# A change to a kernel

A Trainium2 kernel in Tile for eight cores. Each change is traced through the code before it is run; then its result is given, and at the end why.

## The inputs

From the reference program:

~~~python
kernel_name = 'mk_adj_resnorm_d1_adj_r2_fb7ef5'
~~~

The reference program's inputs, by name, type and shape, before any split over the cores:

~~~text
x: bfloat16 [128, 128, 384]
adj: bfloat16 [128, 128, 128]
L0_gnn_Wl: bfloat16 [2, 384, 384]
L0_gnn_bl: bfloat16 [2, 384]
L0_gnn_Ws: bfloat16 [2, 384, 384]
L0_gnn_bs: bfloat16 [2, 384]
L0_gnn_Wr: bfloat16 [2, 384, 384]
L0_gnn_br: bfloat16 [2, 384]
L0_gnn_ln_w: bfloat16 [2, 384]
L0_gnn_ln_b: bfloat16 [2, 384]
~~~

## The kernel

This version passes the check below.

~~~python
import math
import concourse.bass as bass
import concourse.tile as tile
from concourse import mybir
from concourse.kernels.custom_comms.operand import get_peer_info
from concourse.libnrt import PhysicalAddress, logical_to_physical_core_id
AF = mybir.ActivationFunctionType
ALU = mybir.AluOpType
AX = mybir.AxisListType
F32 = mybir.dt.float32
BF16 = mybir.dt.bfloat16
NB = 16
G = 4
NG = NB // G
P = 128
D = 384
C = 3
L = 2
def input_shard_spec():
    return {
        "x": (("core_a", "core_b", "hbm"), None, None),
        "adj": (("core_a", "core_b", "hbm"), None, None),
    }
ORDER = [(0, 0), (1, 0), (2, 0), (0, 1), (3, 0), (1, 1), (2, 1), (3, 1)]
NU = len(ORDER)
PIECES = [(0, 0, 4), (1, 0, 2), (1, 2, 2), (2, 0, 2), (2, 2, 2), (3, 0, 2), (3, 2, 2)]
KAPPA = 2.0 ** -16
ALPHA = KAPPA / math.sqrt(D * 1e-12)
def kernel(tc, ins, outs):
    nc = tc.nc
    x, adj = ins["x"], ins["adj"]
    out = outs[0]
    inv_t = 1.0 / math.sqrt(float(D))
    inv_sqrt_d = 1.0 / math.sqrt(float(D))
    ET = mybir.EngineType
    with (
        tc.sbuf_pool(name="const", bufs=1) as const,
        tc.sbuf_pool(name="work", bufs=2) as work,
        tc.psum_pool(name="pt", bufs=2) as pt,
        tc.psum_pool(name="pu", bufs=2) as pu,
        tc.psum_pool(name="ph", bufs=2) as ph,
        tc.psum_pool(name="pc", bufs=2) as pc,
    ):
        xs = [const.tile([P, G, D], BF16, name=f"x{g}") for g in range(NG)]
        adjs = [const.tile([P, G, P], BF16, name=f"adj{g}") for g in range(NG)]
        biasr = const.tile([P, L, 3, D], BF16, name="biasr")
        bcols = const.tile([P, 3, L, C], BF16, name="bcols")
        gcol_b = const.tile([P, C], BF16, name="gcol_b")
        bcol_b = const.tile([P, C], BF16, name="bcol_b")
        g2 = const.tile([P, D], BF16, name="g2")
        b2 = const.tile([P, D], BF16, name="b2")
        xg = x[:, :, :].rearrange("(b g) i d -> g i b d", g=NG)
        ag = adj[:, :, :].rearrange("(b g) i j -> g i b j", g=NG)
        W = [ins["L0_gnn_W" + t] for t in "lsr"]
        Bv = [ins["L0_gnn_b" + t] for t in "lsr"]
        wraw = {}
        def big():
            return work.tile([P, G * D], BF16, name="big", bufs=6)
        def load_w(l, t, eng):
            wraw[l, t] = big()[:, :C * D].rearrange("p (c d) -> p c d", c=C)
            eng.dma_start(out=wraw[l, t], in_=W[t][l].rearrange("(c p) d -> p c d", p=P))
        def load_bias(l):
            for t in range(3):
                nc.sync.dma_start(
                    out=biasr[:, l, t, :], in_=Bv[t][l, :].unsqueeze(0).broadcast_to([P, D])
                )
        nc.sync.dma_start(out=xs[0][:, 0:2], in_=xg[0][:, 0:2])
        nc.sync.dma_start(out=xs[0][:, 2:4], in_=xg[0][:, 2:4])
        for t in (0, 2, 1):
            load_w(0, t, nc.scalar)
        nc.sync.dma_start(out=adjs[0][:], in_=ag[0])
        for t in range(3):
            nc.sync.dma_start(out=bcols[:, t], in_=Bv[t][:, :].rearrange("l (c p) -> p l c", p=P))
        load_bias(0)
        nc.sync.dma_start(out=xs[1][:], in_=xg[1])
        nc.sync.dma_start(out=adjs[1][:], in_=ag[1])
        for t in (0, 2, 1):
            load_w(1, t, nc.sync)
        load_bias(1)
        nc.sync.dma_start(out=xs[2][:], in_=xg[2])
        nc.sync.dma_start(out=adjs[2][:], in_=ag[2])
        nc.sync.dma_start(out=gcol_b[:], in_=ins["L0_gnn_ln_w"][0, :].rearrange("(c p) -> p c", p=P))
        nc.sync.dma_start(out=bcol_b[:], in_=ins["L0_gnn_ln_b"][0, :].rearrange("(c p) -> p c", p=P))
        nc.sync.dma_start(out=g2[:], in_=ins["L0_gnn_ln_w"][1, :].unsqueeze(0).broadcast_to([P, D]))
        nc.sync.dma_start(out=b2[:], in_=ins["L0_gnn_ln_b"][1, :].unsqueeze(0).broadcast_to([P, D]))
        nc.sync.dma_start(out=xs[3][:], in_=xg[3])
        nc.sync.dma_start(out=adjs[3][:], in_=ag[3])
        onesb = const.tile([P, P], BF16, name="onesb")
        nc.vector.memset(onesb[:], 1.0)
        ident = const.tile([P, P], BF16, name="ident")
        nc.gpsimd.affine_select(
            out=ident[:], in_=onesb[:], compare_op=ALU.is_equal, fill=0.0,
            base=0, pattern=[[-1, P]], channel_multiplier=1,
        )
        mhalf = const.tile([P, G], F32, name="mhalf")
        nc.vector.memset(mhalf[:], -0.5)
        onef = const.tile([P, 1], F32, name="onef")
        nc.vector.memset(onef[:], 1.0)
        notfirst = const.tile([P, 1], F32, name="notfirst")
        nc.gpsimd.affine_select(
            out=notfirst[:], in_=onef[:], compare_op=ALU.is_gt, fill=0.0,
            base=0, pattern=[[0, 1]], channel_multiplier=1,
        )
        zc = const.tile([P, 2], BF16, name="zc")
        zf = const.tile([P, 2], F32, name="zf")
        nc.vector.memset(zf[:], KAPPA * 1e-10)
        nc.vector.tensor_copy(out=zc[:, 0:1], in_=zf[:, 0:1])
        nc.vector.tensor_copy(out=zf[:, 1:2], in_=zc[:, 0:1])
        nc.vector.tensor_tensor(out=zc[:, 1:2], in0=zf[:, 0:1], in1=zf[:, 1:2], op=ALU.subtract)
        H = [const.tile([P, 2, D + 1], BF16, name=f"H{k}") for k in range(4)]
        for h in H:
            nc.vector.memset(h[:, :, D:D + 1], KAPPA)
        gcol = const.tile([P, C], F32, name="gcol")
        bcol = const.tile([P, C], F32, name="bcol")
        bsum = const.tile([P, L * 3], F32, name="bsum")
        recv = [
            const.tile([P, 7, nb, D], BF16, name=f"recv{k}") for k, (_, _, nb) in enumerate(PIECES)
        ]
        def bias_sums():
            ps = pu.tile([P, G, P], F32, name="u")[:, 0, :L * 3]
            for c in range(C):
                nc.tensor.matmul(
                    ps, lhsT=onesb[:], rhs=bcols[:, :, :, c].rearrange("p t l -> p (t l)"),
                    start=(c == 0), stop=(c == C - 1), skip_group_check=True,
                )
            nc.vector.tensor_scalar(
                out=bsum[:], in0=ps, scalar1=1.0 / D, scalar2=None, op0=ALU.mult
            )
        def prep_bias_dve(l):
            for t in range(3):
                k = t * L + l
                yield nc.vector.tensor_scalar(
                    out=biasr[:, l, t, :], in0=biasr[:, l, t, :],
                    scalar1=bsum[:, k:k + 1], scalar2=ALPHA, op0=ALU.subtract, op1=ALU.mult,
                )
            yield nc.vector.tensor_copy(out=biasr[0:1, l, 0, :], in_=biasr[0:1, l, 1, :])
        wT = [[const.tile([P, C, D], BF16, name=f"wT{l}_{t}") for t in range(3)] for l in range(L)]
        nmean = const.tile([P, L, 3, C], F32, name="nmean")
        wsums = {}
        def weight_sums(l, ts):
            if l not in wsums:
                wsums[l] = pu.tile([P, G, P], F32, name="u")[:, 0, :9].rearrange(
                    "p (t c) -> p t c", t=3
                )
            for t in ts:
                for c in range(C):
                    for ec in range(C):
                        nc.tensor.matmul(
                            wsums[l][:, t, c:c + 1], lhsT=wraw[l, t][:, ec, c * P:(c + 1) * P],
                            rhs=onesb[:, 0:1], start=(ec == 0), stop=(ec == C - 1),
                            skip_group_check=True,
                        )
        def weight_means(l, t0, t1):
            nc.vector.tensor_scalar(
                out=nmean[:, l, t0:t1], in0=wsums[l][:, t0:t1], scalar1=-ALPHA / D, scalar2=None,
                op0=ALU.mult,
            )
        def prep_w(l, t, c, eng):
            ps = pt.tile([P, 8 * P], BF16, name="tr")[:, :D]
            def pe():
                for ec in range(C):
                    nc.tensor.transpose(
                        ps[:, ec * P:(ec + 1) * P], wraw[l, t][:, ec, c * P:(c + 1) * P], ident[:]
                    )
            def sb():
                if eng is nc.scalar:
                    eng.activation(
                        wT[l][t][:, c, :], ps, AF.Identity, scale=ALPHA, bias=nmean[:, l, t, c:c + 1]
                    )
                else:
                    eng.tensor_scalar(
                        out=wT[l][t][:, c, :], in0=ps, scalar1=ALPHA, scalar2=nmean[:, l, t, c:c + 1],
                        op0=ALU.mult, op1=ALU.add,
                    )
            return pe, sb
        adj3 = [const.tile([P, G, 3, P], BF16, name=f"adj3_{g}") for g in range(NG)]
        nts = {}
        class Front:
            def __init__(self, u):
                self.g, self.l = ORDER[u]
            def transposes(self):
                g, l = self.g, self.l
                src = xs[g][:] if l == 0 else nts[g]
                self.tA = pt.tile([P, 8 * P], BF16, name="tr")[:].rearrange("p (k i) -> p k i", k=8)
                for c in range(2):
                    for b in range(G):
                        nc.tensor.transpose(
                            self.tA[:, c * G + b, :], src[:, b, c * P:(c + 1) * P], ident[:]
                        )
                self.tB = pt.tile([P, 8 * P], BF16, name="tr")[:].rearrange("p (k i) -> p k i", k=8)
                for b in range(G):
                    nc.tensor.transpose(self.tB[:, b, :], src[:, b, 2 * P:3 * P], ident[:])
                if l == 0:
                    for b in range(G):
                        nc.tensor.transpose(self.tB[:, G + b, :], adjs[g][:, b, :], ident[:])
            def evacuate(self):
                g, l = self.g, self.l
                self.hT = work.tile([P, C, G, P], BF16, name="hT")
                if l == 0:
                    nc.scalar.copy(self.hT[:, 0:2].rearrange("p c b i -> p (c b) i"), self.tA)
                    nc.scalar.copy(self.hT[:, 2], self.tB[:, :G])
                    at = work.tile([P, G, P], BF16, name="adjT")
                    nc.scalar.copy(at[:], self.tB[:, G:])
                    for t, (op, cm) in enumerate(
                        [(ALU.is_gt, 1), (ALU.is_equal, 1), (ALU.is_gt, -1)]
                    ):
                        nc.gpsimd.affine_select(
                            out=adj3[g][:, :, t, :], in_=at[:], compare_op=op, fill=0.0, base=0,
                            pattern=[[0, G], [-cm, P]], channel_multiplier=cm,
                        )
                else:
                    for c in range(C):
                        ps = self.tA[:, c * G:(c + 1) * G] if c < 2 else self.tB[:, :G]
                        nc.scalar.activation(
                            self.hT[:, c], ps, AF.Relu, scale=gcol[:, c:c + 1], bias=bcol[:, c:c + 1]
                        )
            def scores(self):
                self.u = pu.tile([P, G, P], F32, name="u")
                for b in range(G):
                    for c in range(C):
                        nc.tensor.matmul(
                            self.u[:, b, :], lhsT=self.hT[:, c, b, :], rhs=self.hT[:, c, b, :],
                            start=(b == 0 and c == 0), stop=(c == C - 1), skip_group_check=True,
                        )
            def rowmax(self):
                negm = work.tile([P, G], F32, name="negm")
                nc.vector.tensor_reduce(
                    out=negm[:], in_=self.u[:], axis=AX.X, op=ALU.max, negate=True
                )
                self.dm = work.tile([P, G, P], BF16, name="dm")
                nc.vector.tensor_tensor(
                    out=self.dm[:], in0=ident[:].unsqueeze(1).broadcast_to([P, G, P]),
                    in1=negm[:].unsqueeze(2).broadcast_to([P, G, P]), op=ALU.mult,
                )
            def submax(self):
                nc.tensor.matmul(
                    self.u[:], lhsT=onesb[:], rhs=self.dm[:], start=False, stop=True,
                    skip_group_check=True,
                )
            def exp(self):
                self.et = work.tile([P, G, P], BF16, name="et")
                nc.scalar.activation(self.et[:], self.u[:], AF.Exp, scale=inv_t)
            def mask(self):
                self.dl = work.tile([P, G, 3, P], BF16, name="dl")
                nc.vector.tensor_tensor(
                    out=self.dl[:], in0=self.et[:].unsqueeze(2).broadcast_to([P, G, 3, P]),
                    in1=adj3[self.g][:], op=ALU.mult,
                )
            def diag(self):
                self.dg = pu.tile([P, G, P], F32, name="u")
                nc.tensor.matmul(
                    self.dg[:], lhsT=onesb[:], rhs=self.dl[:, :, 1, :], start=True, stop=True
                )
            def diag_sb(self):
                self.db = work.tile([P, G, P], BF16, name="db")
                nc.scalar.copy(self.db[:], self.dg[:])
            def own_state(self):
                self.hs = work.tile([P, C, G, P], BF16, name="hs")
                nc.vector.tensor_tensor(
                    out=self.hs[:], in0=self.hT[:],
                    in1=self.db[:].unsqueeze(1).broadcast_to([P, C, G, P]), op=ALU.mult,
                )
                nc.vector.tensor_copy(out=self.dl[0:1, :, 0, :], in_=self.db[0:1, :, :])
        fronts = {}
        hps, cps, sss, rr, t2s, ys, sums, sqs = {}, {}, {}, {}, {}, {}, {}, {}
        def unit(s):
            return s // G, s % G, ORDER[s // G][0], ORDER[s // G][1]
        def states(s):
            u, b, g, l = unit(s)
            f = fronts[u]
            for e, t in enumerate((0, 2)):
                hp = ph.tile([P, D], F32, name="hp")
                for c in range(C):
                    nc.tensor.matmul(
                        hp[:], lhsT=f.hT[:, c, b, :], rhs=wT[l][t][:, c, :],
                        start=(c == 0), stop=(c == C - 1),
                    )
                hps[s, e] = hp
        def states_sb(s):
            u, b, g, l = unit(s)
            h = H[s % len(H)]
            nc.vector.scalar_tensor_tensor(
                out=h[:, 0, :D], in0=hps.pop((s, 0))[:], scalar=notfirst[:], in1=biasr[:, l, 0, :],
                op0=ALU.mult, op1=ALU.add,
            )
            nc.vector.tensor_tensor(
                out=h[:, 1, :D], in0=hps.pop((s, 1))[:], in1=biasr[:, l, 2, :], op=ALU.add
            )
        def context(s):
            u, b, g, l = unit(s)
            f, h = fronts[u], H[s % len(H)]
            cp = cps[s] = pc.tile([P, D + 1], F32, name="cp")
            for c in range(C):
                nc.tensor.matmul(
                    cp[:, :D], lhsT=f.hs[:, c, b, :], rhs=wT[l][1][:, c, :],
                    start=(c == 0), stop=False, skip_group_check=True,
                )
            for e, t in enumerate((0, 2)):
                nc.tensor.matmul(
                    cp[:], lhsT=f.dl[:, b, t, :], rhs=h[:, e, :], start=False, stop=False,
                    skip_group_check=True,
                )
            for k in range(2):
                nc.tensor.matmul(
                    cp[:, D:D + 1], lhsT=f.et[:, b, :], rhs=zc[:, k:k + 1], start=False, stop=(k == 1),
                    skip_group_check=True,
                )
        def square(s):
            ss = work.tile([P, 1], F32, name="ss", bufs=4)
            junk = work.tile([P, D + 1], BF16, name="junk1")
            nc.scalar.activation(junk[:], cps[s][:], AF.Square, scale=inv_sqrt_d, accum_out=ss[:])
            r = rr[s] = work.tile([P, 1], F32, name="r", bufs=4)
            nc.gpsimd.tensor_tensor(out=r[:], in0=ss[:], in1=mhalf[:, 0:1], op=ALU.pow)
        def normed1(s):
            u, b, g, l = unit(s)
            if b == 0:
                nts[g] = big()[:].rearrange("p (b d) -> p b d", b=G)
            nc.scalar.activation(
                nts[g][:, b, :], cps.pop(s)[:, :D], AF.Identity, scale=rr.pop(s)[:]
            )
        def normed2(s):
            t0 = work.tile([P, D], BF16, name="t0")
            nc.scalar.activation(t0[:], cps.pop(s)[:, :D], AF.Identity, scale=rr.pop(s)[:])
            t1 = work.tile([P, D], BF16, name="t1")
            nc.gpsimd.tensor_tensor(out=t1[:], in0=t0[:], in1=g2[:], op=ALU.mult)
            t2 = t2s[s] = work.tile([P, D], BF16, name="t2", bufs=3)
            nc.gpsimd.tensor_tensor(out=t2[:], in0=t1[:], in1=b2[:], op=ALU.add)
        def normed2_dve(s):
            t1 = work.tile([P, D], BF16, name="t1")
            nc.vector.scalar_tensor_tensor(
                out=t1[:], in0=cps.pop(s)[:, :D], scalar=rr.pop(s)[:], in1=g2[:],
                op0=ALU.mult, op1=ALU.mult,
            )
            t2 = t2s[s] = work.tile([P, D], BF16, name="t2", bufs=3)
            nc.vector.tensor_tensor(out=t2[:], in0=t1[:], in1=b2[:], op=ALU.add)
        def residual(s):
            u, b, g, l = unit(s)
            if b == 0:
                ys[g] = big()[:].rearrange("p (b d) -> p b d", b=G)
                sums[g] = work.tile([P, G], F32, name="sums")
                sqs[g] = work.tile([P, G], F32, name="sqs")
            nc.vector.scalar_tensor_tensor(
                out=ys[g][:, b, :], in0=t2s.pop(s)[:], scalar=0.0, in1=xs[g][:, b, :],
                op0=ALU.max, op1=ALU.add, accum_out=sums[g][:, b:b + 1],
            )
        def residual_sq(s):
            u, b, g, l = unit(s)
            junk = work.tile([P, D], BF16, name="junk")
            nc.scalar.activation(
                junk[:], ys[g][:, b, :], AF.Square, scale=inv_sqrt_d, accum_out=sqs[g][:, b:b + 1]
            )
        stat = {}
        def stats(k):
            g, b0, nb = PIECES[k]
            sm, sq = sums[g][:, b0:b0 + nb], sqs[g][:, b0:b0 + nb]
            mu = work.tile([P, G], F32, name="mu")[:, :nb]
            v = work.tile([P, G], F32, name="v")[:, :nb]
            rs = work.tile([P, G], F32, name="rs")[:, :nb]
            nc.vector.scalar_tensor_tensor(
                out=v, in0=sm, scalar=-1.0 / (D * D), in1=sm, op0=ALU.mult, op1=ALU.mult
            )
            nc.vector.tensor_tensor(out=v, in0=v, in1=sq, op=ALU.add)
            nc.vector.tensor_scalar(
                out=v, in0=v, scalar1=0.0, scalar2=1e-5, op0=ALU.max, op1=ALU.add
            )
            nc.gpsimd.tensor_tensor(out=rs, in0=v, in1=mhalf[:, :nb], op=ALU.pow)
            nc.vector.tensor_scalar(out=mu, in0=sm, scalar1=1.0 / D, scalar2=None, op0=ALU.mult)
            stat[k] = mu, rs
        def result(k):
            g, b0, nb = PIECES[k]
            mu, rs = stat.pop(k)
            for j in range(nb):
                nc.vector.tensor_scalar(
                    out=xs[g][:, b0 + j, :], in0=ys[g][:, b0 + j, :],
                    scalar1=mu[:, j:j + 1], scalar2=rs[:, j:j + 1],
                    op0=ALU.subtract, op1=ALU.mult,
                )
        o_cols = out[:, :, :].rearrange("(r b g) p f -> g b p r f", r=8, g=NG)
        o_rows = out[:, :, :].rearrange("(k g) p f -> g p k f", g=NG)
        def exchange(cc, k):
            g, b0, nb = PIECES[k]
            nc.sync.dma_start(out=o_rows[g][:, b0:b0 + nb], in_=xs[g][:, b0:b0 + nb])
            for arm in tc.SwitchCoreId([ET.Pool, ET.SP], n=128):
                base = arm.logical - arm.logical % 8
                me = arm.logical % 8
                pa = [
                    PhysicalAddress.from_phys(
                        logical_to_physical_core_id(base + r, arm.node_id_4), node_id=arm.node_id_4
                    )
                    for r in range(8)
                ]
                peers = [get_peer_info(p, pa[0]) for p in pa]
                if me == 0:
                    n = sum(bin(q.peer_dma_mask).count("1") for q in peers[1:])
                    got = recv[k][:]
                    cc.wait_inc(cc.sems[k], n, acquire=[got])
                    if nb == G:
                        nc.sync.dma_start(
                            out=o_rows[g][:, G:], in_=got.rearrange("p r b f -> p (r b) f")
                        )
                    else:
                        for b in range(nb):
                            nc.sync.dma_start(out=o_cols[g][b0 + b][:, 1:], in_=got[:, :, b, :])
                else:
                    q = peers[me]
                    cc.remote_dma(
                        recv[k][:, me - 1], xs[g][:, b0:b0 + nb], remote_sem=cc.sems[k],
                        pid=q.peer_pid, routing_id=q.peer_routing_id,
                        dma_engine_mask=q.peer_dma_mask,
                    )
        NS = NU * G
        plan = {}
        def at(s, phase, fn):
            plan.setdefault((s, phase), []).append(fn)
        for u in range(1, NU):
            f = fronts[u] = Front(u)
            s0 = (u - 1) * G
            if u > 1:
                at(s0 - 1, "pe_y", f.transposes)
                at(s0, "act_front", f.evacuate)
            at(s0 + 1, "pe_x", f.scores)
            at(s0 + 1, "dve_front", f.rowmax)
            at(s0 + 2, "pe_x", f.submax)
            at(s0 + 2, "act_front", f.exp)
            at(s0 + 2, "dve_front", f.mask)
            at(s0 + 3, "pe_x", f.diag)
            at(s0 + 3, "act_front", f.diag_sb)
            at(s0 + 3, "dve_front", f.own_state)
        for s in range(NS):
            u, b, g, l = unit(s)
            at(s + 1, "act_sq", lambda s=s: square(s))
            if l == 0:
                at(s + 1, "act_n", lambda s=s: normed1(s))
            elif s < NS - 2:
                at(s + 1, "act_n", lambda s=s: normed2(s))
                at(s + 2, "dve_fin", lambda s=s: residual(s))
                at(s + 3, "act_first", lambda s=s: residual_sq(s))
            else:
                at(s + 1, "dve_fin", lambda s=s: normed2_dve(s))
                at(s + 1, "dve_fin", lambda s=s: residual(s))
                at(s + 2, "act_first", lambda s=s: residual_sq(s))
        for k, (g, b0, nb) in enumerate(PIECES):
            u = ORDER.index((g, 1))
            s = u * G + b0 + nb - 1
            d = 3 if s < NS - 2 else 2
            at(s + d, "dve_first", lambda k=k: stats(k))
            at(s + d, "dve_out", lambda k=k: result(k))
            at(s + d + 1, "exchange", k)
        todo = [(1, t, c) for t in (0, 2, 1) for c in range(C)]
        at(0, "pe_y", lambda: weight_sums(1, (0, 1, 2)))
        at(1, "dve_late", lambda: weight_means(1, 0, 3))
        free = [1, 2, 2, 4, 5, 6, 8, 9, 10]
        for (l, t, c), s in zip(todo, free):
            box = []
            def start(l=l, t=t, c=c, box=box):
                box.extend(prep_w(l, t, c, nc.scalar))
                box[0]()
            at(s, "pe_y", start)
            at(s + 1, "act_late", lambda box=box: box[1]())
        def late_consts():
            list(prep_bias_dve(1))
            nc.vector.tensor_copy(out=gcol[:], in_=gcol_b[:])
            nc.vector.tensor_copy(out=bcol[:], in_=bcol_b[:])
        at(4, "dve_late", late_consts)
        f = fronts[0] = Front(0)
        f.transposes()
        f.evacuate()
        f.scores()
        f.rowmax()
        f.submax()
        f.exp()
        f.mask()
        f.diag()
        f.diag_sb()
        f.own_state()
        n = 0
        for t in (0, 2, 1):
            weight_sums(0, (t,))
            weight_means(0, t, t + 1)
            for c in range(C):
                for fn in prep_w(0, t, c, nc.scalar if n % 2 else nc.vector):
                    fn()
                n += 1
        bias_sums()
        for i in prep_bias_dve(0):
            tc.keep_in_program_order(i)
        fronts[1].transposes()
        fronts[1].evacuate()
        with tc.collective(
            replica_groups=[list(range(8))], shared_outs=[r[:] for r in recv], sems=len(PIECES)
        ) as cc, tc.manual_schedule(engines={ET.PE, ET.Activation, ET.DVE, ET.Pool}):
            states(0)
            states_sb(0)
            for s in range(NS + 8):
                def run(*phases):
                    for p in phases:
                        for fn in plan.pop((s, p), []):
                            fn()
                if s + 1 < NS:
                    states(s + 1)
                run("act_first", "dve_first", "act_sq")
                if s + 1 < NS:
                    states_sb(s + 1)
                for k in plan.pop((s, "exchange"), []):
                    exchange(cc, k)
                run("pe_x", "act_front", "act_n", "dve_front", "dve_fin")
                run("act_late", "dve_late", "dve_out")
                if s < NS:
                    context(s)
                run("pe_y")
                if s == G * 3:
                    cc.wait_entry_barrier(synchronizes=[])
        assert not plan, plan.keys()
~~~

## The check

Each version is built for the chip and then run in the instruction-level simulator with its race detector on. The run must end, and the outputs must be finite and agree with the reference within bounds. A version can fail by a data race, a semaphore race, a deadlock, NaN or inf, wrong values, a read of memory that it has not written, or a refusal by the build. The simulator fills memory that was never written with NaN and refuses most reads of bytes that still belong to an earlier tile. Tile gives a tile its slot at its first write; tiles of one tag take their slots in the order in which the code first writes them, while other ready work may be reordered; a deadlock over slots is found when the kernel is built.

## Change 1, to the kernel above

~~~diff
--- before.py
+++ after.py
@@ -10,7 +10,7 @@
 F32 = mybir.dt.float32
 BF16 = mybir.dt.bfloat16
 NB = 16
-G = 4
+G = 2
 NG = NB // G
 P = 128
 D = 384
@@ -21,9 +21,13 @@
         "x": (("core_a", "core_b", "hbm"), None, None),
         "adj": (("core_a", "core_b", "hbm"), None, None),
     }
-ORDER = [(0, 0), (1, 0), (2, 0), (0, 1), (3, 0), (1, 1), (2, 1), (3, 1)]
+ORDER = [(0, 0), (1, 0), (2, 0)]
+for _g in range(NG):
+    ORDER.append((_g, 1))
+    if _g + 3 < NG:
+        ORDER.append((_g + 3, 0))
 NU = len(ORDER)
-PIECES = [(0, 0, 4), (1, 0, 2), (1, 2, 2), (2, 0, 2), (2, 2, 2), (3, 0, 2), (3, 2, 2)]
+PIECES = [(0, 1), (2, 3), (4,), (5,), (6,), (7,)]
 KAPPA = 2.0 ** -16
 ALPHA = KAPPA / math.sqrt(D * 1e-12)
 def kernel(tc, ins, outs):
@@ -54,37 +58,38 @@
         W = [ins["L0_gnn_W" + t] for t in "lsr"]
         Bv = [ins["L0_gnn_b" + t] for t in "lsr"]
         wraw = {}
+        def load_w(l, t, eng):
+            wraw[l, t] = const.tile([P, C, D], BF16, name=f"wraw{l}_{t}")[:]
+            eng.dma_start(out=wraw[l, t], in_=W[t][l].rearrange("(c p) d -> p c d", p=P))
         def big():
-            return work.tile([P, G * D], BF16, name="big", bufs=6)
-        def load_w(l, t, eng):
-            wraw[l, t] = big()[:, :C * D].rearrange("p (c d) -> p c d", c=C)
-            eng.dma_start(out=wraw[l, t], in_=W[t][l].rearrange("(c p) d -> p c d", p=P))
+            return work.tile([P, G, D], BF16, name="big", bufs=8)
         def load_bias(l):
             for t in range(3):
                 nc.sync.dma_start(
                     out=biasr[:, l, t, :], in_=Bv[t][l, :].unsqueeze(0).broadcast_to([P, D])
                 )
-        nc.sync.dma_start(out=xs[0][:, 0:2], in_=xg[0][:, 0:2])
-        nc.sync.dma_start(out=xs[0][:, 2:4], in_=xg[0][:, 2:4])
+        def load_x(g):
+            nc.sync.dma_start(out=xs[g][:], in_=xg[g])
+            nc.sync.dma_start(out=adjs[g][:], in_=ag[g])
+        load_x(0)
         for t in (0, 2, 1):
             load_w(0, t, nc.scalar)
-        nc.sync.dma_start(out=adjs[0][:], in_=ag[0])
         for t in range(3):
             nc.sync.dma_start(out=bcols[:, t], in_=Bv[t][:, :].rearrange("l (c p) -> p l c", p=P))
+        load_x(1)
         load_bias(0)
-        nc.sync.dma_start(out=xs[1][:], in_=xg[1])
-        nc.sync.dma_start(out=adjs[1][:], in_=ag[1])
+        load_x(2)
         for t in (0, 2, 1):
             load_w(1, t, nc.sync)
+        load_x(3)
         load_bias(1)
-        nc.sync.dma_start(out=xs[2][:], in_=xg[2])
-        nc.sync.dma_start(out=adjs[2][:], in_=ag[2])
         nc.sync.dma_start(out=gcol_b[:], in_=ins["L0_gnn_ln_w"][0, :].rearrange("(c p) -> p c", p=P))
         nc.sync.dma_start(out=bcol_b[:], in_=ins["L0_gnn_ln_b"][0, :].rearrange("(c p) -> p c", p=P))
+        load_x(4)
         nc.sync.dma_start(out=g2[:], in_=ins["L0_gnn_ln_w"][1, :].unsqueeze(0).broadcast_to([P, D]))
         nc.sync.dma_start(out=b2[:], in_=ins["L0_gnn_ln_b"][1, :].unsqueeze(0).broadcast_to([P, D]))
-        nc.sync.dma_start(out=xs[3][:], in_=xg[3])
-        nc.sync.dma_start(out=adjs[3][:], in_=ag[3])
+        for g in range(5, NG):
+            load_x(g)
         onesb = const.tile([P, P], BF16, name="onesb")
         nc.vector.memset(onesb[:], 1.0)
         ident = const.tile([P, P], BF16, name="ident")
@@ -113,11 +118,9 @@
         gcol = const.tile([P, C], F32, name="gcol")
         bcol = const.tile([P, C], F32, name="bcol")
         bsum = const.tile([P, L * 3], F32, name="bsum")
-        recv = [
-            const.tile([P, 7, nb, D], BF16, name=f"recv{k}") for k, (_, _, nb) in enumerate(PIECES)
-        ]
+        recv = [const.tile([P, 7 * G, D], BF16, name=f"recv{g}") for g in range(NG)]
         def bias_sums():
-            ps = pu.tile([P, G, P], F32, name="u")[:, 0, :L * 3]
+            ps = pc.tile([P, D + 1], F32, name="cp")[:, :L * 3]
             for c in range(C):
                 nc.tensor.matmul(
                     ps, lhsT=onesb[:], rhs=bcols[:, :, :, c].rearrange("p t l -> p (t l)"),
@@ -139,9 +142,8 @@
         wsums = {}
         def weight_sums(l, ts):
             if l not in wsums:
-                wsums[l] = pu.tile([P, G, P], F32, name="u")[:, 0, :9].rearrange(
-                    "p (t c) -> p t c", t=3
-                )
+                ps = pc.tile([P, D + 1], F32, name="cp") if l == 0 else pu.tile([P, G * P], F32, name="u")
+                wsums[l] = ps[:, :9].rearrange("p (t c) -> p t c", t=3)
             for t in ts:
                 for c in range(C):
                     for ec in range(C):
@@ -157,22 +159,19 @@
             )
         def prep_w(l, t, c, eng):
             ps = pt.tile([P, 8 * P], BF16, name="tr")[:, :D]
-            def pe():
-                for ec in range(C):
-                    nc.tensor.transpose(
-                        ps[:, ec * P:(ec + 1) * P], wraw[l, t][:, ec, c * P:(c + 1) * P], ident[:]
-                    )
-            def sb():
-                if eng is nc.scalar:
-                    eng.activation(
-                        wT[l][t][:, c, :], ps, AF.Identity, scale=ALPHA, bias=nmean[:, l, t, c:c + 1]
-                    )
-                else:
-                    eng.tensor_scalar(
-                        out=wT[l][t][:, c, :], in0=ps, scalar1=ALPHA, scalar2=nmean[:, l, t, c:c + 1],
-                        op0=ALU.mult, op1=ALU.add,
-                    )
-            return pe, sb
+            for ec in range(C):
+                nc.tensor.transpose(
+                    ps[:, ec * P:(ec + 1) * P], wraw[l, t][:, ec, c * P:(c + 1) * P], ident[:]
+                )
+            if eng is nc.scalar:
+                eng.activation(
+                    wT[l][t][:, c, :], ps, AF.Identity, scale=ALPHA, bias=nmean[:, l, t, c:c + 1]
+                )
+            else:
+                eng.tensor_scalar(
+                    out=wT[l][t][:, c, :], in0=ps, scalar1=ALPHA, scalar2=nmean[:, l, t, c:c + 1],
+                    op0=ALU.mult, op1=ALU.add,
+                )
         adj3 = [const.tile([P, G, 3, P], BF16, name=f"adj3_{g}") for g in range(NG)]
         nts = {}
         class Front:
@@ -180,27 +179,23 @@
                 self.g, self.l = ORDER[u]
             def transposes(self):
                 g, l = self.g, self.l
-                src = xs[g][:] if l == 0 else nts[g]
-                self.tA = pt.tile([P, 8 * P], BF16, name="tr")[:].rearrange("p (k i) -> p k i", k=8)
-                for c in range(2):
+                src = xs[g] if l == 0 else nts[g]
+                self.tr = pt.tile([P, 8 * P], BF16, name="tr")[:].rearrange("p (k i) -> p k i", k=8)
+                for c in range(C):
                     for b in range(G):
                         nc.tensor.transpose(
-                            self.tA[:, c * G + b, :], src[:, b, c * P:(c + 1) * P], ident[:]
+                            self.tr[:, c * G + b, :], src[:, b, c * P:(c + 1) * P], ident[:]
                         )
-                self.tB = pt.tile([P, 8 * P], BF16, name="tr")[:].rearrange("p (k i) -> p k i", k=8)
-                for b in range(G):
-                    nc.tensor.transpose(self.tB[:, b, :], src[:, b, 2 * P:3 * P], ident[:])
                 if l == 0:
                     for b in range(G):
-                        nc.tensor.transpose(self.tB[:, G + b, :], adjs[g][:, b, :], ident[:])
+                        nc.tensor.transpose(self.tr[:, C * G + b, :], adjs[g][:, b, :], ident[:])
             def evacuate(self):
                 g, l = self.g, self.l
-                self.hT = work.tile([P, C, G, P], BF16, name="hT")
+                self.hT = work.tile([P, C, G, P], BF16, name="hT", bufs=3)
                 if l == 0:
-                    nc.scalar.copy(self.hT[:, 0:2].rearrange("p c b i -> p (c b) i"), self.tA)
-                    nc.scalar.copy(self.hT[:, 2], self.tB[:, :G])
+                    nc.scalar.copy(self.hT[:].rearrange("p c b i -> p (c b) i"), self.tr[:, :C * G])
                     at = work.tile([P, G, P], BF16, name="adjT")
-                    nc.scalar.copy(at[:], self.tB[:, G:])
+                    nc.scalar.copy(at[:], self.tr[:, C * G:])
                     for t, (op, cm) in enumerate(
                         [(ALU.is_gt, 1), (ALU.is_equal, 1), (ALU.is_gt, -1)]
                     ):
@@ -210,12 +205,12 @@
                         )
                 else:
                     for c in range(C):
-                        ps = self.tA[:, c * G:(c + 1) * G] if c < 2 else self.tB[:, :G]
                         nc.scalar.activation(
-                            self.hT[:, c], ps, AF.Relu, scale=gcol[:, c:c + 1], bias=bcol[:, c:c + 1]
+                            self.hT[:, c], self.tr[:, c * G:(c + 1) * G], AF.Relu,
+                            scale=gcol[:, c:c + 1], bias=bcol[:, c:c + 1],
                         )
             def scores(self):
-                self.u = pu.tile([P, G, P], F32, name="u")
+                self.u = pu.tile([P, G * P], F32, name="u")[:].rearrange("p (b i) -> p b i", b=G)
                 for b in range(G):
                     for c in range(C):
                         nc.tensor.matmul(
@@ -225,7 +220,7 @@
             def rowmax(self):
                 negm = work.tile([P, G], F32, name="negm")
                 nc.vector.tensor_reduce(
-                    out=negm[:], in_=self.u[:], axis=AX.X, op=ALU.max, negate=True
+                    out=negm[:], in_=self.u, axis=AX.X, op=ALU.max, negate=True
                 )
                 self.dm = work.tile([P, G, P], BF16, name="dm")
                 nc.vector.tensor_tensor(
@@ -234,12 +229,12 @@
                 )
             def submax(self):
                 nc.tensor.matmul(
-                    self.u[:], lhsT=onesb[:], rhs=self.dm[:], start=False, stop=True,
+                    self.u, lhsT=onesb[:], rhs=self.dm[:], start=False, stop=True,
                     skip_group_check=True,
                 )
             def exp(self):
                 self.et = work.tile([P, G, P], BF16, name="et")
-                nc.scalar.activation(self.et[:], self.u[:], AF.Exp, scale=inv_t)
+                nc.scalar.activation(self.et[:], self.u, AF.Exp, scale=inv_t)
             def mask(self):
                 self.dl = work.tile([P, G, 3, P], BF16, name="dl")
                 nc.vector.tensor_tensor(
@@ -247,13 +242,13 @@
                     in1=adj3[self.g][:], op=ALU.mult,
                 )
             def diag(self):
-                self.dg = pu.tile([P, G, P], F32, name="u")
+                self.dg = pu.tile([P, G * P], F32, name="u")[:].rearrange("p (b i) -> p b i", b=G)
                 nc.tensor.matmul(
-                    self.dg[:], lhsT=onesb[:], rhs=self.dl[:, :, 1, :], start=True, stop=True
+                    self.dg, lhsT=onesb[:], rhs=self.dl[:, :, 1, :], start=True, stop=True
                 )
             def diag_sb(self):
                 self.db = work.tile([P, G, P], BF16, name="db")
-                nc.scalar.copy(self.db[:], self.dg[:])
+                nc.scalar.copy(self.db[:], self.dg)
             def own_state(self):
                 self.hs = work.tile([P, C, G, P], BF16, name="hs")
                 nc.vector.tensor_tensor(
@@ -314,7 +309,7 @@
         def normed1(s):
             u, b, g, l = unit(s)
             if b == 0:
-                nts[g] = big()[:].rearrange("p (b d) -> p b d", b=G)
+                nts[g] = big()
             nc.scalar.activation(
                 nts[g][:, b, :], cps.pop(s)[:, :D], AF.Identity, scale=rr.pop(s)[:]
             )
@@ -336,7 +331,7 @@
         def residual(s):
             u, b, g, l = unit(s)
             if b == 0:
-                ys[g] = big()[:].rearrange("p (b d) -> p b d", b=G)
+                ys[g] = big()
                 sums[g] = work.tile([P, G], F32, name="sums")
                 sqs[g] = work.tile([P, G], F32, name="sqs")
             nc.vector.scalar_tensor_tensor(
@@ -350,12 +345,11 @@
                 junk[:], ys[g][:, b, :], AF.Square, scale=inv_sqrt_d, accum_out=sqs[g][:, b:b + 1]
             )
         stat = {}
-        def stats(k):
-            g, b0, nb = PIECES[k]
-            sm, sq = sums[g][:, b0:b0 + nb], sqs[g][:, b0:b0 + nb]
-            mu = work.tile([P, G], F32, name="mu")[:, :nb]
-            v = work.tile([P, G], F32, name="v")[:, :nb]
-            rs = work.tile([P, G], F32, name="rs")[:, :nb]
+        def stats(g):
+            sm, sq = sums[g][:], sqs[g][:]
+            mu = work.tile([P, G], F32, name="mu")[:]
+            v = work.tile([P, G], F32, name="v")[:]
+            rs = work.tile([P, G], F32, name="rs")[:]
             nc.vector.scalar_tensor_tensor(
                 out=v, in0=sm, scalar=-1.0 / (D * D), in1=sm, op0=ALU.mult, op1=ALU.mult
             )
@@ -363,23 +357,20 @@
             nc.vector.tensor_scalar(
                 out=v, in0=v, scalar1=0.0, scalar2=1e-5, op0=ALU.max, op1=ALU.add
             )
-            nc.gpsimd.tensor_tensor(out=rs, in0=v, in1=mhalf[:, :nb], op=ALU.pow)
+            nc.gpsimd.tensor_tensor(out=rs, in0=v, in1=mhalf[:, :G], op=ALU.pow)
             nc.vector.tensor_scalar(out=mu, in0=sm, scalar1=1.0 / D, scalar2=None, op0=ALU.mult)
-            stat[k] = mu, rs
-        def result(k):
-            g, b0, nb = PIECES[k]
-            mu, rs = stat.pop(k)
-            for j in range(nb):
+            stat[g] = mu, rs
+        o_rows = out[:, :, :].rearrange("(k g) p f -> g p k f", g=NG)
+        def result(g):
+            mu, rs = stat.pop(g)
+            for b in range(G):
                 nc.vector.tensor_scalar(
-                    out=xs[g][:, b0 + j, :], in0=ys[g][:, b0 + j, :],
-                    scalar1=mu[:, j:j + 1], scalar2=rs[:, j:j + 1],
+                    out=xs[g][:, b, :], in0=ys[g][:, b, :],
+                    scalar1=mu[:, b:b + 1], scalar2=rs[:, b:b + 1],
                     op0=ALU.subtract, op1=ALU.mult,
                 )
-        o_cols = out[:, :, :].rearrange("(r b g) p f -> g b p r f", r=8, g=NG)
-        o_rows = out[:, :, :].rearrange("(k g) p f -> g p k f", g=NG)
+            nc.sync.dma_start(out=o_rows[g][:, :G], in_=xs[g][:])
         def exchange(cc, k):
-            g, b0, nb = PIECES[k]
-            nc.sync.dma_start(out=o_rows[g][:, b0:b0 + nb], in_=xs[g][:, b0:b0 + nb])
             for arm in tc.SwitchCoreId([ET.Pool, ET.SP], n=128):
                 base = arm.logical - arm.logical % 8
                 me = arm.logical % 8
@@ -390,42 +381,45 @@
                     for r in range(8)
                 ]
                 peers = [get_peer_info(p, pa[0]) for p in pa]
-                if me == 0:
-                    n = sum(bin(q.peer_dma_mask).count("1") for q in peers[1:])
-                    got = recv[k][:]
-                    cc.wait_inc(cc.sems[k], n, acquire=[got])
-                    if nb == G:
-                        nc.sync.dma_start(
-                            out=o_rows[g][:, G:], in_=got.rearrange("p r b f -> p (r b) f")
-                        )
-                    else:
-                        for b in range(nb):
-                            nc.sync.dma_start(out=o_cols[g][b0 + b][:, 1:], in_=got[:, :, b, :])
-                else:
+                for g in PIECES[k]:
+                    if me == 0:
+                        continue
                     q = peers[me]
                     cc.remote_dma(
-                        recv[k][:, me - 1], xs[g][:, b0:b0 + nb], remote_sem=cc.sems[k],
+                        recv[g][:, (me - 1) * G:me * G], xs[g][:], remote_sem=cc.sems[k],
                         pid=q.peer_pid, routing_id=q.peer_routing_id,
                         dma_engine_mask=q.peer_dma_mask,
                     )
+                if me == 0:
+                    n = sum(bin(q.peer_dma_mask).count("1") for q in peers[1:])
+                    cc.wait_inc(
+                        cc.sems[k], n * len(PIECES[k]), acquire=[recv[g][:] for g in PIECES[k]]
+                    )
+                    for g in PIECES[k]:
+                        nc.sync.dma_start(out=o_rows[g][:, G:], in_=recv[g][:])
         NS = NU * G
         plan = {}
         def at(s, phase, fn):
             plan.setdefault((s, phase), []).append(fn)
-        for u in range(1, NU):
+        for u in range(NU):
             f = fronts[u] = Front(u)
-            s0 = (u - 1) * G
-            if u > 1:
-                at(s0 - 1, "pe_y", f.transposes)
-                at(s0, "act_front", f.evacuate)
-            at(s0 + 1, "pe_x", f.scores)
-            at(s0 + 1, "dve_front", f.rowmax)
-            at(s0 + 2, "pe_x", f.submax)
-            at(s0 + 2, "act_front", f.exp)
-            at(s0 + 2, "dve_front", f.mask)
-            at(s0 + 3, "pe_x", f.diag)
-            at(s0 + 3, "act_front", f.diag_sb)
-            at(s0 + 3, "dve_front", f.own_state)
+            s0 = u * G
+            late = 1 if u == NU - 1 else 0
+            if s0 - 5 >= 0:
+                at(s0 - 5 + 2 * late, "pe_y", f.transposes)
+            if s0 - 4 >= 0:
+                at(s0 - 4 + 2 * late, "act_front", f.evacuate)
+            if s0 - 3 >= 0:
+                at(s0 - 3 + late, "pe_y" if late else "pe_x", f.scores)
+                at(s0 - 3 + 2 * late, "dve_first" if late else "dve_front", f.rowmax)
+            if s0 - 2 >= 0:
+                at(s0 - 2 + late, "pe_x", f.submax)
+                at(s0 - 2 + late, "act_front", f.exp)
+                at(s0 - 2 + late, "dve_front", f.mask)
+            if s0 - 1 >= 0:
+                at(s0 - 1, "pe_y" if late else "pe_x", f.diag)
+                at(s0 - 1 + late, "act_front", f.diag_sb)
+                at(s0 - 1 + late, "dve_front", f.own_state)
         for s in range(NS):
             u, b, g, l = unit(s)
             at(s + 1, "act_sq", lambda s=s: square(s))
@@ -439,56 +433,53 @@
                 at(s + 1, "dve_fin", lambda s=s: normed2_dve(s))
                 at(s + 1, "dve_fin", lambda s=s: residual(s))
                 at(s + 2, "act_first", lambda s=s: residual_sq(s))
-        for k, (g, b0, nb) in enumerate(PIECES):
-            u = ORDER.index((g, 1))
-            s = u * G + b0 + nb - 1
-            d = 3 if s < NS - 2 else 2
-            at(s + d, "dve_first", lambda k=k: stats(k))
-            at(s + d, "dve_out", lambda k=k: result(k))
+        for k, gs in enumerate(PIECES):
+            for g in gs:
+                s = ORDER.index((g, 1)) * G + G - 1
+                d = 3 if s < NS - 2 else 2
+                at(s + d, "dve_first", lambda g=g: stats(g))
+                at(s + d, "dve_out", lambda g=g: result(g))
             at(s + d + 1, "exchange", k)
-        todo = [(1, t, c) for t in (0, 2, 1) for c in range(C)]
         at(0, "pe_y", lambda: weight_sums(1, (0, 1, 2)))
-        at(1, "dve_late", lambda: weight_means(1, 0, 3))
-        free = [1, 2, 2, 4, 5, 6, 8, 9, 10]
-        for (l, t, c), s in zip(todo, free):
-            box = []
-            def start(l=l, t=t, c=c, box=box):
-                box.extend(prep_w(l, t, c, nc.scalar))
-                box[0]()
-            at(s, "pe_y", start)
-            at(s + 1, "act_late", lambda box=box: box[1]())
+        at(1, "dve_first", lambda: weight_means(1, 0, 3))
+        todo = [(t, c) for t in (0, 2, 1) for c in range(C)]
+        for n, ((t, c), s) in enumerate(zip(todo, [1, 1, 2, 2, 3, 3, 4, 4, 5])):
+            at(s, "w", lambda n=n, t=t, c=c: prep_w(1, t, c, nc.vector if n % 2 else nc.scalar))
         def late_consts():
             list(prep_bias_dve(1))
             nc.vector.tensor_copy(out=gcol[:], in_=gcol_b[:])
             nc.vector.tensor_copy(out=bcol[:], in_=bcol_b[:])
-        at(4, "dve_late", late_consts)
-        f = fronts[0] = Front(0)
-        f.transposes()
-        f.evacuate()
-        f.scores()
-        f.rowmax()
-        f.submax()
-        f.exp()
-        f.mask()
-        f.diag()
-        f.diag_sb()
-        f.own_state()
-        n = 0
-        for t in (0, 2, 1):
-            weight_sums(0, (t,))
-            weight_means(0, t, t + 1)
-            for c in range(C):
-                for fn in prep_w(0, t, c, nc.scalar if n % 2 else nc.vector):
+        at(3, "dve_late", late_consts)
+        def start():
+            n = 0
+            f = fronts[0]
+            steps = {
+                0: [f.transposes, f.evacuate],
+                1: [f.scores, f.rowmax],
+                2: [f.submax, f.exp, f.mask],
+            }
+            for k, t in enumerate((0, 2, 1)):
+                for fn in steps[k]:
                     fn()
-                n += 1
-        bias_sums()
-        for i in prep_bias_dve(0):
-            tc.keep_in_program_order(i)
-        fronts[1].transposes()
-        fronts[1].evacuate()
+                weight_sums(0, (t,))
+                weight_means(0, t, t + 1)
+                for c in range(C):
+                    prep_w(0, t, c, nc.scalar if n % 2 else nc.vector)
+                    n += 1
+            f.diag()
+            f.diag_sb()
+            f.own_state()
+            bias_sums()
+            list(prep_bias_dve(0))
+            fronts[1].transposes()
+            fronts[1].evacuate()
+            fronts[1].scores()
+            fronts[1].rowmax()
+            fronts[2].transposes()
         with tc.collective(
             replica_groups=[list(range(8))], shared_outs=[r[:] for r in recv], sems=len(PIECES)
         ) as cc, tc.manual_schedule(engines={ET.PE, ET.Activation, ET.DVE, ET.Pool}):
+            start()
             states(0)
             states_sb(0)
             for s in range(NS + 8):
@@ -507,7 +498,7 @@
                 run("act_late", "dve_late", "dve_out")
                 if s < NS:
                     context(s)
-                run("pe_y")
-                if s == G * 3:
+                run("pe_y", "w")
+                if s == 7:
                     cc.wait_entry_barrier(synchronizes=[])
         assert not plan, plan.keys()
~~~

### Trace

1. The diff, hunk by hunk.
- `G` 4→2, so `NG` is 8; `ORDER` becomes a loop; `PIECES` becomes tuples of groups.
- Loads: `wraw` moves to `const`; `big` becomes `[P, G, D]`, `bufs=8`; `load_x(g)` loads `xs` and `adjs`.
- `recv`: eight tiles `[P, 7 * G, D]`; `bias_sums` and the layer 0 `wsums` move to tag `cp` in `pc`, while layer 1 stays in `u`.
- `prep_w` runs whole, without the `pe`/`sb` split.
- `Front`: one `tr` tile replaces `tA`/`tB`; `hT` has `bufs=3`; `u` and `dg` become `[P, G * P]`.
- `stats`, `result`, `exchange`: per group; the own-row store moves into `result`; one semaphore per piece.
- Plan: fronts move to `s0-5`…`s0-1`, with a `late` variant for the last unit; weight preparation moves to phase "w" at steps 1 to 5; `late_consts` moves from step 4 to step 3.
- `start()` moves inside the collective and the manual schedule; the entry barrier wait is at `s == 7`.

2. Unit order. The literal gives (0,0), (1,0), (2,0). The loop appends (0,1), (3,0), (1,1), (4,0), (2,1), (5,0), (3,1), (6,0), (4,1), (7,0), (5,1), (6,1), (7,1). So `NU` is 16 and `NS` is 32. Each group occurs once per layer. Group 0's layer 1 is u=3, with s0=6.

3. PSUM shapes. `tr` is 8×128 bf16, 2048 bytes, one bank. With C·G=6 blocks for x and G=2 for adj, the indices run 0..7 and fit. `u` is 256 fp32, 1024 bytes. `cp` is 385 fp32, and `[:, :9]` and `[:, :6]` lie inside it. Four pools of two banks make 8 banks, which is the whole of PSUM and unchanged.

4. SBUF. `recv` is 8·14·384·2 = 86016 bytes, against 7·16·384·2 = 86016 before. `wraw` plus `big` is 13824 + 12288, against 18432. The `hT`, `dl`, `hs`, `et` and `dm` tiles shrink. Growth is small at most, so this closes.

5. First trips of the plan. For u=0 all conditions `s0 - k >= 0` fail, and `start()` runs that whole front. For u=1 (s0=2), `start()` does transposes, evacuate, scores and rowmax; the plan gives submax, exp and mask at step 0 and diag at step 1. `context(2)` is at step 2, so these come in time. For u=2 (s0=4), transposes are in `start()`, evacuate is at 0, scores at 1, submax at 2 and diag at 3. Both units are covered.

6. u=3, group 0, layer 1, s0=6. `at(s0 - 5 + 2 * late, "pe_y", f.transposes)` with late=0 gives step 1. It reads `src = nts[g]` through `src[:, b, c * P:(c + 1) * P]` for b=0 and b=1. Who writes those bytes?
`normed1` does, by `at(s + 1, "act_n", lambda s=s: normed1(s))`. Group 0's layer 0 is u=0, with s=0 and s=1. So `nts[0][:, 0, :]` is written in step 1, and `nts[0][:, 1, :]` in step 2.
Step 1 runs "act_n" before "pe_y", so b=0 is there. The b=1 half is written only in the next step, after the transposes have been issued.

7. Could Tile reorder the read behind the later write? The loop runs under `tc.manual_schedule` with PE and Activation named, and dependencies follow the traced accesses. A read traced before a write makes that write wait for the read, not the reverse. Nor is there an earlier writer of the b=1 half: `big()` makes a fresh tile at `normed1(0)`, and `wraw` no longer uses the tag, so this is the first `big` tile. The half is memory never written. The suspicion stands.

8. The same unit's evacuate is at s0-4 = step 2, "act_front". It reads `scale=gcol[:, c:c + 1], bias=bcol[:, c:c + 1]`. Their only writers are in `late_consts`, now `at(3, "dve_late", late_consts)`. Step 2 precedes step 3, so `gcol` and `bcol` are read before any write to those tiles. This is a second read of the same kind, and it does not depend on step 6. Both match a first layer 1 unit that starts at s0=8 (transposes 3, evacuate 4), whereas this order starts it at 6.

9. The other layer 1 units. (1,1) is u=5, s0=10: transposes at 5; `nts[1]` is written at 3 and 4. (2,1) is u=7, s0=14: transposes at 9, writes at 5 and 6. (3,1) is u=9: transposes at 13, writes at 9 and 10. (6,1) is u=14, s0=28: transposes at 23; (6,0) is u=10, s=20 and 21, written at 21 and 22. The last, u=15, s0=30, late=1: transposes at 27; (7,0) is u=12, s=24 and 25, written at 25 and 26. These close; group 0 alone is early.

10. The late unit: evacuate at 28 in "act_front", scores at 28 in "pe_y" afterwards, rowmax at 29 in "dve_first", submax at 29, mask at 29 in "dve_front", diag at 29 in "pe_y", own_state at 30 before `context(30)`. This holds.

11. Layer 1 weights: `prep_w` runs at steps 1 to 5. `states(6)` is first issued at step 5, ahead of that step's "w". It uses t=0 and t=2, which are n=0..5 at steps 1 to 3. `context(6)` at step 6 uses t=1, n=6..8 at steps 4, 4 and 5. `late_consts` at step 3 prepares `biasr` for layer 1 before `states_sb(6)` at step 5. These are in time.

12. `tr` slots at step 1: u=3's transposes take one slot until evacuate at step 2, and two `prep_w` calls follow. Could the second one wait for ever? Each `prep_w` now evacuates its own tile before the next starts, and slots come from a free pool, so the other slot serves both. No cycle shows.

13. Exchange: piece 0 covers groups 0 and 1, and the receiver waits for `n * len(PIECES[k])`, which matches two sends from each of seven peers. The slices `(me - 1) * G:me * G` cover 0..13. The step is taken from the last g, which finishes later. Counts agree.

14. Weighing. Two reads come before their writer on every schedule: `nts[0][:, 1, :]` by the transposes of step 1, and `gcol`/`bcol` by the Relu of step 2. The first is met earlier. As that memory holds the NaN fill, a NaN report is the nearest alternative, but the cause met first is the read of unwritten memory. The forecast is failure by an uninitialised read.

Verdict before the run: it reads memory that it has not written, or goes out of bounds (chance of passing: 3 in 100).

### Result

The version read memory that it had not written, or went out of bounds.

~~~text
concourse.bass_interp.WorkerFailure: Worker process crashed during simulation: 1 (exit code 1), 2 (exit code 1), 3 (exit code 1), 4 (exit code 1), 5 (exit code 1), 6 (exit code 1), 7 (exit code 1), 8 (exit code 1)
Worker 1 raised RuntimeError: Attempt to read data for sbuf tensor bcol_200 (id: 46) accessed memory that's uninitialized
(The other workers' errors are in this exception's `raised`, and on stderr.)
~~~

## Trying a fix

Step 8 found this: `bcol_200` is `bcol`, read at step 2 and written by `late_consts` at step 3, because `ORDER` starts group 0's layer 1 at s0=6. Starting it at s0=8 also closes the `nts[0]` read of step 6; delaying constants alone would not.

~~~diff
--- before.py
+++ after.py
@@ -22,9 +22,9 @@
         "adj": (("core_a", "core_b", "hbm"), None, None),
     }
-ORDER = [(0, 0), (1, 0), (2, 0)]
+ORDER = [(0, 0), (1, 0), (2, 0), (3, 0)]
 for _g in range(NG):
     ORDER.append((_g, 1))
-    if _g + 3 < NG:
-        ORDER.append((_g + 3, 0))
+    if _g + 4 < NG:
+        ORDER.append((_g + 4, 0))
 NU = len(ORDER)
 PIECES = [(0, 1), (2, 3), (4,), (5,), (6,), (7,)]
~~~

Group 0's layer 1 now transposes at step 3 and evacuates at step 4, after the `nts[0]` writes of steps 1 and 2 and the constants of step 3. `NU` stays 16, and every group still occurs once per layer. Four layer 0 groups run ahead, so more `nts` tiles stay live, but at most three at once beside about two `ys`, within eight `big` slots. A fault hidden in the exchange or the late unit remains the main risk. Chance of passing: 90 in 100.

The patched version passed the check.

The run confirms that starting group 0's layer 1 at s0=8 passes the check, not on a chip. This cures both early reads; neither was tested alone. Delaying the constants would close neither read, and moving them earlier would close only the reads of `gcol` and `bcol`. The patch trades the lead of three layer 0 groups for one of four. By the code, the other place to mend is unit 3's plan: its transposes in "pe_y" of step 2, its evacuate in step 3, its scores and rowmax after that evacuate, and `late_consts` in step 2. That was not run.

## Why change 1 failed

A read must be traced after the write that supplies it; otherwise no dependency can make it wait. The rule comes from the traced order in the code and from the message. Before the change, unit 3's transposes fell in step 7 and its evacuate in step 8, after `normed1` in steps 1 to 4 and `late_consts` in step 4. By the code a chip would be harmed too: the Relu would use whatever bytes lay in those tiles (not run).

The trace in hindsight. The forecast was right, and step 8 decided it. Step 6 found a second early read by the code, the unwritten half of `nts[0]`; the patched version lacks it, since its transposes in step 3 follow the write in step 2.

Step 14 says of the `nts` read "The first is met earlier"; the report does not bear this out. The transposes do come earlier in program order; why the report names `bcol` rather than that half, the printed text does not show.

Step 10 places the late unit's scores at 28 in "pe_y". The code has `"pe_y" if late else "pe_x"`, so they are in "pe_y" of step 28. That phase comes after "act_front", where "pe_x" would come before it, so the order that step 10 concludes holds.

Step 12, "No cycle shows", is borne out: a deadlock over slots is found when the kernel is built, and the failing version was built and crashed only during simulation. Its crash left the exchange counts of step 13 open. The patched version keeps those lines and passed, which agrees with step 13.

To carry over. When a change shifts the steps or the unit order of a software-pipelined plan, compute the step and the phase of each read and of its writer, including late-prepared constants such as `gcol` and `bcol`. Begin with the unit that follows its writers most closely, here the first unit of the second layer.
